# A change to a kernel

A Trainium2 kernel in raw Bass. Each change is traced through the code before it is run; then its result is given, and at the end why.

## The inputs

The reference program's inputs, by name, type and shape:

~~~text
x: float32 [16, 128, 256]
ctx_1024: float32 [16, 128, 256]
mask_BxS2_ff1: float32 [16, 128]
L0_xattn_Wq: float32 [256, 256]
L0_xattn_bq: float32 [256]
L0_xattn_Wk: float32 [256, 256]
L0_xattn_bk: float32 [256]
L0_xattn_Wv: float32 [256, 256]
L0_xattn_bv: float32 [256]
L0_xattn_Wo: float32 [256, 256]
L0_xattn_bo: float32 [256]
L0_ffn_Wr: float32 [256, 8]
L0_ffn_rb: float32 [8]
L0_ffn_W1: float32 [8, 256, 512]
L0_ffn_W2: float32 [8, 512, 256]
L0_ffn_W3: float32 [8, 256, 512]
L0_ffn_Ws1: float32 [256, 512]
L0_ffn_Ws2: float32 [512, 256]
L0_ffn_Ws3: float32 [256, 512]
L1_xattn_Wq: float32 [256, 256]
L1_xattn_bq: float32 [256]
L1_xattn_Wk: float32 [256, 256]
L1_xattn_bk: float32 [256]
L1_xattn_Wv: float32 [256, 256]
L1_xattn_bv: float32 [256]
L1_xattn_Wo: float32 [256, 256]
L1_xattn_bo: float32 [256]
L1_ffn_router_weight: float32 [16, 256]
L1_ffn_e_bias: float32 [16]
L1_ffn_gate_w: float32 [16, 128, 256]
L1_ffn_up_w: float32 [16, 128, 256]
L1_ffn_down_w: float32 [16, 256, 128]
L1_ffn_sh_gate_w: float32 [256, 256]
L1_ffn_sh_up_w: float32 [256, 256]
L1_ffn_sh_down_w: float32 [256, 256]
~~~

## The kernel

This version passes the check below. Parts that the changes do not touch are left out, as marked.

~~~python
from contextlib import ExitStack
import numpy as np
import concourse.bass as bass
from concourse import mybir
B, S, D = 16, 128, 256
HEADS, HD = 16, 16
P = 128
KT = D // P
BLK = 4
NBLK = B // BLK
TOK = B * S
N = BLK * S
GRP = 4
NG = HEADS // GRP
# ... lines 15 to 23 left out
TILES = (TOK * TOP0 + E0 * (TILE - 1)) // TILE
SHARED = UNITS - 2
BIG = 3.3895313892515355e38
def program(nc, x, ctxT, maskrow, tab_in, ident_in, aw, ab, arow, rw, rrow, fw, sort_in, sorted_x, sorted_y, out):
# ... lines 28 to 33 left out
    with ctx:
        def sb(stack, name, shape, dt):
            return stack.enter_context(nc.sbuf_tensor(name, shape, dt))
        def sem(name):
            return ctx.enter_context(nc.semaphore(name))
# ... lines 39 to 48 left out
        zero_col = sb(ctx, "zero_col", [P, 1], F32)
        rope_tab = sb(ctx, "rope_tab", [P, 2, 2, S], F32)
        zero_row = sb(ctx, "zero_row", [P, D], F32)
        first_row = sb(ctx, "first_row", [P, P], BF16)
        mask_b = sb(ctx, "mask_b", [P, B * S], BF16)
        bias_col = [sb(ctx, f"bias_col{l}", [P, 8], F32) for l in range(2)]
        bv_row = [sb(ctx, f"bv_row{l}", [P, D], F32) for l in range(2)]
        bo_row = [sb(ctx, f"bo_row{l}", [P, D], F32) for l in range(2)]
        NE, TOPS = [E0, E1], [TOP0, TOP1]
        route_w = [sb(ctx, f"route_w{l}", [P, KT, NE[l]], F32) for l in range(2)]
        route_wr = [sb(ctx, f"route_wr{l}", [P, KT, 2, NE[l]], F32R) for l in range(2)]
        route_b = [sb(ctx, f"route_b{l}", [P, NE[l]], F32) for l in range(2)]
# ... lines 61 to 70 left out
        at = ExitStack()
        ctx_raw = sb(at, "ctx_raw", [P, KT, N], F32)
        ctx_hi = sb(at, "ctx_hi", [P, KT, N], F32R)
        ctx_lo = sb(at, "ctx_lo", [P, KT, N], F32R)
        aw_hi = sb(at, "aw_hi", [P, 6, KT, D], F32R)
# ... lines 76 to 86 stand in the diff
        rden = sb(at, "rden", [P, 2, HEADS // 2], F32)
        o_raw = sb(at, "o_raw", [P, 2, HEADS // 2, VW], F32)
        o_sb = sb(at, "o_sb", [P, BLK, HEADS, HD], F32)
        oT_hi = sb(at, "oT_hi", [P, KT, N], F32R)
        oT_lo = sb(at, "oT_lo", [P, KT, N], F32R)
        st = ExitStack()
        prob = sb(st, "prob", [P, RING, N], F32)
        st.close()
        xn = sb(at, "xn", [P, 2, BLK, D], F32)
        aw_raw = sb(at, "aw_raw", [P, 2, KT * D], F32)
# ... lines 97 to 114 stand in the diff
        before_bf = sb(ft, "before_bf", [P, P], BF16)
        ones_bf = sb(ft, "ones_bf", [P, P], BF16)
        pick_bf = sb(ft, "pick_bf", [P, B + 1, E0], BF16)
        pos = sb(ft, "pos", [P, B, E0], F32)
# ... lines 119 to 123 left out
        cmp_t = sb(ft, "cmp_t", [P, TILES, E0], F32)
        of_tile = sb(ft, "of_tile", [P, TILES], F32)
        w_row = sb(ft, "w_row", [P, 2, TILES], F32)
        w_idx = sb(ft, "w_idx", [P, 2, TILES], I32)
# ... lines 128 to 133 stand in the diff
        s_vset = sem("s_vset")
        s_rope = sem("s_rope")
        s_wsplit = [sem(f"s_route_split{l}") for l in range(2)]
        def stage_sems(names, l):
            return {n: sem(f"{n}_{l}") for n in names}
        LN = {n: sem(n) for n in ("ln_stat", "ln_var", "ln_std", "ln_rstd", "ln_xn", "ln_T", "ln_hi", "ln_lo")}
        AT = [stage_sems(["aw_in0", "aw_in1", "kdma0", "kdma1", "aw_hi", "aw_lo", "ctx_in", "ctx_hi", "ctx_lo",
# ... lines 141 to 144 left out
        FF = [stage_sems(["w_in0", "w_in1", "w_hi", "w_lo", "up", "act", "hid", "hhi", "hlo", "y", "acc",
                          "route"], l) for l in range(2)]
        RT = {n: sem(n) for n in ("rlog", "rcopy", "rfun_in", "rfun")}
        TS = stage_sems(["const_in", "const", "pick", "rank", "idx", "xzero", "scatter", "w_in0", "w_in1", "w_hi", "w_lo",
                         "x_in0", "x_in1", "xT", "xhi", "xlo", "up", "act", "hid", "hhi", "hlo", "down", "ycopy",
                         "y_out0", "y_out1", "back0", "back1", "back2", "back3", "add"], "tile")
        PAIRS = TILES // 2
# ... lines 152 to 157 stand in the diff
        STEPS = 2 * NBLK
        def step_no(it, ls):
            return it * STEPS + ls
        def tile_no(it, ls, j, J):
            return it * (STEPS * J) + (ls * J + j)
# ... lines 163 to 186 stand in the diff
                        if b >= 2:
                            sp.wait_ge(a["score"], n * GROUPS + (b - 1) * NG)
                        for g2 in range(2):
                            for j in range(GRP):
                                rows = slice(64 * g2 + HD * j, 64 * g2 + HD * (j + 1))
# ... lines 192 to 198 stand in the diff
                        dst = sorted_x.rearrange("(p i r) d -> i p r d", p=P, i=2)[i]
                        sp.dma_start(dst, zero_row[:].unsqueeze(1).to_broadcast([P, TILES, D])).then_inc(TS["xzero"], 16)
                sp.wait_ge(a["kzero"], 2)
                with sp.Fori(0, NBLK - 1) as n:
                    sp.wait_ge(a["ctx_lo"], n + 1)
                    sp.dma_start(ctx_raw[:], ctxT[:, :, ds(n * N + N, N)]).then_inc(a["ctx_in"], 16)
                    keys(n)
                keys(NBLK - 1)
                sp.wait_ge(a["xadd"], 2 * NBLK)
                for par in range(2):
                    sp.dma_start(w_raw[:, par, 0:768 * J], fw[l][par + (0 if l else SHARED), :, :]).then_inc(f[f"w_in{par}"], 16)
# ... lines 210 to 249 left out
        def _(pool):
            def add_bias(m, bo, a):
                for n in range(NBLK):
                    pool.wait_ge(LN["ln_xn"], 4 * (NBLK * m + n) + 4)
                    rows = xres[:, BLK * n:BLK * (n + 1), :]
                    nc.gpsimd.tensor_tensor(rows, rows, bo[:].unsqueeze(1).to_broadcast([P, BLK, D]),
                                            ALU.add).then_inc(a["xbo"], 1)
            def split_unit(f, it, par, W):
                pool.wait_ge(f[f"w_in{par}"], it * 16 + 16)
                raw = w_raw[:, par, 0:W]
                nc.gpsimd.tensor_tensor(w_hi[par][:, 0:W], raw, zero_col[:].to_broadcast([P, W]),
                                        ALU.subtract).then_inc(f["w_hi"], 1)
# ... lines 262 to 279 stand in the diff
                    tile_weights(0, h)
                pool.wait_ge(TS["xzero"], 32)
                pool.wait_ge(LN["ln_xn"], 2 * B)
# ... lines 283 to 291 left out
                for q in range(2):
                    pool.wait_ge(TS[f"y_out{q}"], 16 * ((TILES + 1 - q) // 2))
# ... lines 294 to 299 stand in the diff
                        nc.gpsimd.indirect_dma_start(
                            out=xn_all[:, 8 * (n % 2) + 2 * (b % BLK) + r, :], out_offset=None, in_=sorted_y,
                            in_offset=bass.IndirectOffsetOnAxis(ap=place[:, r, b:b + 1], axis=0),
                            bounds_check=TILES * TILE - 1, oob_is_err=True).then_inc(TS[f"back{n}"], 16)
            nc.gpsimd.memset(first_row[:], 0.0).then_inc(s_set, 1)
            nc.gpsimd.memset(mask_b[:], 0.0).then_inc(s_set, 1)
            nc.gpsimd.memset(eps_col[:], EPS).then_inc(s_set, 1)
            nc.gpsimd.memset(zero_col[:], 0.0).then_inc(s_set, 1)
# ... lines 308 to 330 stand in the diff
                        rest = v32[:, h].rearrange("p b (h d) -> p (b h) d", h=HEADS)
                        pool.wait_ge(a["vhi"], m * 2 + (h + 1))
                        nc.gpsimd.tensor_tensor(rest, rest, parts[:, :, 0:16], ALU.subtract).then_inc(a["vres"], 1)
                        pool.wait_ge(a["vres"], m * 2 + (h + 1))
                        nc.gpsimd.tensor_tensor(parts[:, :, 18:34], rest,
                                                zero_col[:].unsqueeze(2).to_broadcast([P, 2 * HEADS, HD]),
                                                ALU.subtract).then_inc(a["vmid"], 1)
# ... lines 338 to 345 stand in the diff
                        pool.wait_ge(a["oadd"], n * 16 + (2 * c + 1))
                        nc.gpsimd.tensor_tensor(dst, dst, raw[:, :, 34:50], ALU.add).then_inc(a["oadd"], 1)
                        pool.wait_ge(a["oadd"], n * 16 + (2 * c + 2))
# ... lines 349 to 361 stand in the diff
                if l == 0:
                    sorting()
                    continue
# ... lines 365 to 369 left out
        def _(act):
            def ln_act(m, xn_of=lambda n, t: xn[:, n % 2, t, :]):
                for n in range(NBLK + 1):
                    if n < NBLK:
                        act.wait_ge(LN["ln_var"], 4 * (NBLK * m + n) + 4)
                        nc.scalar.activation(std[:, n, :], meanvar[:, n, :, 1], ACT.Sqrt,
                                             bias=eps_col[:]).then_inc(LN["ln_std"], 1)
                        act.wait_ge(LN["ln_rstd"], 2 * (NBLK * m + n) + 2)
                        for t in range(BLK):
                            nc.scalar.activation(xn_of(n, t), xres[:, BLK * n + t, :], ACT.Identity,
                                                 bias=shift[:, n, t:t + 1],
                                                 scale=rstd[:, n, t:t + 1]).then_inc(LN["ln_xn"], 1)
                    for k in range(KT if n else 0):
                        act.wait_ge(LN["ln_T"], 2 * (NBLK * m + n) + k - 1)
                        nc.scalar.activation(xT_hi[:, k, N * (n - 1):N * n], bank[2 * ((n - 1) % 2) + k][:],
                                             ACT.Copy).then_inc(LN["ln_hi"], 1)
            def tile_weights_high(it, s):
                act.wait_ge(TS[f"w_in{s % 2}"], (it * 2 + (s // 2 + 1)) * 16)
                if s == 2 and isinstance(it, int) and it == 0:
# ... lines 389 to 395 stand in the diff
                    act.wait_ge(TS["up"], it * 4 + (2 * q - 2))
                nc.scalar.activation(xsT_hi[:, q].rearrange("p k t -> p (k t)"), bank[4][:], ACT.Copy).then_inc(TS["xhi"], 1)
            def tile_out(it, q):
# ... lines 399 to 401 left out
                nc.scalar.activation(y_sb[:, q].rearrange("p c d -> p (c d)"), bank[5 + q][:], ACT.Copy).then_inc(TS["ycopy"], 1)
            def tile_step(it, s, ahead, more, first):
                act.wait_ge(TS["up"], it * 4 + (s + 1))
                nc.scalar.activation(act_sb[:, s % 2, :], bank[2 * (s % 2) + 1][:], ACT.Silu).then_inc(TS["act"], 1)
                if s % 2 == 0 and more:
                    tile_rows_high(it + s // 2, 1 - s // 2)
                act.wait_ge(TS["hid"], it * 4 + (s + 1))
                if not (first and s < 2):
                    act.wait_ge(TS["down"], it * 4 + (s - 1))
# ... lines 411 to 417 stand in the diff
                    else:
                        tile_out(it, 0)
            def experts(f, J, it, first, between=None):
                for ls in range(STEPS):
                    if between and ls >= STEPS - 2:
                        between(ls - (STEPS - 2))
                    for j in range(J):
# ... lines 425 to 430 left out
                            act.wait_ge(f["y"], (step_no(it, ls) - 1) * 2)
# ... lines 432 to 445 stand in the diff
                def unit_high(m, i):
                    if l == 1:
                        act.wait_ge(a["proj"], m * 4 + (i + 1))
                        if i >= 2:
                            act.wait_ge(a["qklo"], m * 4 + (i - 1))
                        nc.scalar.activation(qk[:, i % 2, :], bank[2 * (i % 2)][:], ACT.Identity,
                                             bias=bias_col[l][:, i:i + 1],
                                             scale=0.25 if i >= 2 else 1.0).then_inc(a["qk"], 1)
                    act.wait_ge(a["qk"], m * 4 + (i + 1))
                    dst = k_parts if i < 2 else q_parts
                    nc.scalar.activation(dst[:, 0, i % 2, :], qk[:, i % 2, :], ACT.Copy).then_inc(a["qkhi"], 1)
# ... lines 457 to 480 left out
                def attend(n, build):
# ... lines 482 to 499 left out
                    for k in range(KT):
                        act.wait_ge(a["oT"], n * 2 + (k + 1))
                        nc.scalar.activation(oT_hi[:, k, :], bank[4 + k][:], ACT.Copy).then_inc(a["ohi"], 1)
                    if build:
# ... lines 504 to 512 stand in the diff
                    attend(n, True)
                attend(NBLK - 1, False)
                ln_act(2 * l + 1, (lambda n, t: xn[:, n % 2, t, :]) if l else (lambda n, t: xn_all[:, BLK * n + t, :]))
# ... lines 516 to 518 left out
                nc.scalar.activation(logit[:, :, 0:E], prods[:, :, 0, :], ACT.Copy,
                                     scale=LOGIT_SCALE if l == 0 else 1.0).then_inc(RT["rcopy"], 1)
                act.wait_ge(RT["rfun_in"], l + 1)
                nc.scalar.activation(rt[1][:, :, 0:E], rt[1][:, :, 0:E],
# ... lines 523 to 528 stand in the diff
                    with act.Fori(0, PAIRS - 2) as pair:
                        for s in range(4):
# ... lines 531 to 545 stand in the diff
                    experts(f, J, it, False)
        @block.vector
        def _(dve):
            def ln_dve(m, ready):
                def statistics(n):
                    ready(n)
                    for t in range(BLK):
                        nc.vector.bn_stats(stats[:, n % 2, t, :], xres[:, BLK * n + t, :]).then_inc(LN["ln_stat"], 1)
                    for t in range(BLK):
                        dve.wait_ge(LN["ln_stat"], 4 * (NBLK * m + n) + t + 1)
                        nc.vector.bn_aggr(meanvar[:, n, t, :], stats[:, n % 2, t, :]).then_inc(LN["ln_var"], 1)
# ... lines 557 to 647 left out
            def sort_tokens(V, link, picked, weights):
# ... lines 649 to 677 left out
                link(V.tensor_reduce(of_tile[:], cmp_t[:], AX.X, ALU.add))
                link(V.tensor_scalar(of_tile[:], of_tile[:], float(E - 1), float(2 * P), ALU.min, ALU.mult))
                link(V.tensor_scalar(w_row[:, 0], of_tile[:], lane, None, ALU.add))
                link(V.tensor_scalar(w_row[:, 1], w_row[:, 0], float(P), None, ALU.add))
# ... lines 682 to 688 stand in the diff
                nc.vector.tensor_tensor(xsT_lo[:, q].rearrange("p k t -> p (k t)"), bank[4][:],
                                        xsT_hi[:, q].rearrange("p k t -> p (k t)").bitcast(F32),
                                        ALU.subtract).then_inc(TS["xlo"], 1)
            def tile_step(it, s, ahead, more):
                dve.wait_ge(TS["act"], it * 4 + (s + 1))
                nc.vector.tensor_tensor(hid[:, s % 2, :], bank[2 * (s % 2)][:], act_sb[:, s % 2, :],
                                        ALU.mult).then_inc(TS["hid"], 1)
                if s % 2 == 0 and more:
                    tile_rows_low(it + s // 2, 1 - s // 2)
                dve.wait_ge(TS["hhi"], it * 4 + (s + 1))
                nc.vector.tensor_tensor(hid_lo[:, s % 2, 0, :], hid[:, s % 2, :],
                                        hid_hi[:, s % 2, 0, :].bitcast(F32),
                                        ALU.subtract).then_inc(TS["hlo"], 1)
                if ahead:
                    tile_weights_low(it + s // 2, (s + 2) % 4)
            def tiles_back(n):
# ... lines 705 to 727 left out
            def experts(f, J, it, first, between=None):
                for ls in range(STEPS):
                    if between and ls >= STEPS - 2:
                        between(ls - (STEPS - 2))
                    for j in range(J):
                        t, r = tile_no(it, ls, j, J), (ls * J + j) % 2
                        dve.wait_ge(f["act"], t + 1)
                        nc.vector.tensor_tensor(hid[:, r, :], bank[2 * r][:], act_sb[:, r, :],
                                                ALU.mult).then_inc(f["hid"], 1)
# ... lines 737 to 739 left out
                        elif not first:
                            acc(f, it - 1, ls - 2 + STEPS, subs, False)
                        dve.wait_ge(f["hhi"], t + 1)
# ... lines 743 to 761 stand in the diff
                        dve.wait_ge(a["proj"], m * 4 + (i + 1))
                        if i >= 2:
                            dve.wait_ge(a["qklo"], m * 4 + (i - 1))
                        for c, dst in enumerate((qk, rope_b)):
                            nc.vector.scalar_tensor_tensor(
                                out=dst[:, r].rearrange("p (b s) -> p b s", b=BLK),
                                in0=bank[2 * r + c][:].rearrange("p (b s) -> p b s", b=BLK),
# ... lines 769 to 777 stand in the diff
                    nc.vector.tensor_tensor(dst[:, 1, r, :], qk[:, r, :], dst[:, 0, r, :].bitcast(F32),
                                            ALU.subtract).then_inc(a["qklo"], 1)
                def values(m):
                    for h in range(2):
                        dve.wait_ge(a["vps"], m * 2 + (h + 1))
                        nc.vector.tensor_tensor(v32[:, h], bank[h][:].rearrange("p (b d) -> p b d", b=2),
                                                bv_row[l][:].unsqueeze(1).to_broadcast([P, 2, D]),
                                                ALU.add).then_inc(a["v32"], 1)
                def shifted(n, i):
# ... lines 787 to 791 left out
                    if g % 2 == 0:
                        dve.wait_ge(a["max"], n * GROUPS + (i + 1))
                        nc.vector.tensor_tensor(prob[:, i % RING, :].rearrange("p (h t) -> p h t", h=GRP), grp,
                                                mx.unsqueeze(2).to_broadcast([P, GRP, S]),
                                                ALU.add).then_inc(a["sub"], 1)
                def denominators(n, c):
                    dve.wait_ge(a["ocopy"], n * 8 + (c + 1))
                    nc.vector.reciprocal(rden[:, c % 2, :], o_raw[:, c % 2, :, HD]).then_inc(a["rden"], 1)
                def attend(n, build):
                    for i in range(GROUPS):
                        if i + NG < GROUPS:
                            shifted(n, i + NG)
                        elif build:
                            unit_build(n + 1, i % NG)
# ... lines 806 to 815 stand in the diff
                        values(n + 1)
                    for k in range(KT):
                        dve.wait_ge(a["ohi"], n * 2 + (k + 1))
                        nc.vector.tensor_tensor(oT_lo[:, k, :], bank[4 + k][:], oT_hi[:, k, :].bitcast(F32),
                                                ALU.subtract).then_inc(a["olo"], 1)
# ... lines 821 to 824 left out
                    for h in range(2):
                        dve.wait_ge(a["wo"], n * 2 + (h + 1))
                        rows = xres[:, ds(n * BLK + 2 * h, 2), :] if not isinstance(n, int) else \
# ... lines 828 to 837 stand in the diff
                    attend(n, True)
                attend(NBLK - 1, False)
                ln_dve(2 * l + 1, lambda n: dve.wait_ge(a["xadd"], 2 * n + 2))
                dve.wait_ge(RT["rlog"], l + 1)
                route(l, f)
                if l == 0:
# ... lines 844 to 853 left out
                    left = TILES % 2
# ... lines 855 to 866 left out
        def _(pe):
            def ln_pe(m, xn_of=lambda n, t: xn[:, n % 2, t, :], then=lambda n: None):
                for n in range(NBLK):
                    pe.wait_ge(LN["ln_xn"], 4 * (NBLK * m + n) + 4)
                    if n >= 2:
                        pe.wait_ge(LN["ln_lo"], 2 * (NBLK * m + n) - 2)
                    for k in range(KT):
                        for t in range(BLK):
                            last = nc.tensor.transpose(bank[2 * (n % 2) + k][:, P * t:P * (t + 1)],
                                                       xn_of(n, t)[:, P * k:P * (k + 1)], ident[:])
                        last.then_inc(LN["ln_T"], 1)
                    if n >= 1:
                        then(n - 1)
                then(NBLK - 1)
# ... lines 881 to 968 left out
            def tile_step(it, s, turn, ahead, first):
                if s % 2 == 0 and turn:
                    tile_turn(it + s // 2, 1 - s // 2)
                if ahead:
                    tile_up(it + (s + 1) // 4, (s + 1) % 4, first and s < 3)
                tile_down(it, s, first)
            def experts(l, f, J, it, first, final):
                for ls in range(STEPS):
                    if ls + 1 < STEPS:
                        up(l, f, J, it, ls + 1, first)
# ... lines 979 to 992 stand in the diff
                    if i == 0:
                        pe.wait_ge(a["ctx_lo"], m + 1)
                    if i >= 2:
                        pe.wait_ge(a["qk"], m * 4 + (i - 1))
                    elif not first:
                        pe.wait_ge(a["exp"], (m - 1) * GROUPS + (14 + 2 * i))
                    for c, w in enumerate(UNIT_W[l][i]):
                        def wt(part):
                            return lambda k: part[:, w, k, P * (i % 2):P * (i % 2 + 1)]
                        if i < 2:
                            right = (lambda k: ctx_hi[:, k, :], lambda k: ctx_lo[:, k, :])
                        else:
                            right = (lambda k: xT_hi[:, k, block_cols(m)], lambda k: xT_lo[:, k, block_cols(m)])
# ... lines 1006 to 1012 stand in the diff
                                        (lambda k: ctx_hi[:, k, rows], lambda k: ctx_lo[:, k, rows]),
                                        (lambda k: aw_hi[:, V_W[l], k, :], lambda k: aw_lo[:, V_W[l], k, :]))
                        if b % 2:
                            last.then_inc(a["vps"], 1)
                def scores(n, i):
                    b, g = divmod(i, NG)
                    if i == 0:
                        pe.wait_ge(a["qklo"], n * 4 + 4)
                        pe.wait_ge(a["v32"], n * 2 + 2)
                    if b >= 1 and g % 2 == 0:
                        pe.wait_ge(a["sub"], n * 8 + (i - NG) // 2 + 1)
# ... lines 1024 to 1061 left out
                def attend(n, build):
# ... lines 1063 to 1085 left out
                    for b in range(BLK):
                        rows = slice(P * b, P * (b + 1))
                        last = products(bank[6 + b // 2][:, D * (b % 2):D * (b % 2 + 1)],
                                        (lambda k: oT_hi[:, k, rows], lambda k: oT_lo[:, k, rows]),
# ... lines 1090 to 1098 stand in the diff
                    attend(n, True)
                attend(NBLK - 1, False)
                E = NE[l]
                def router(n):
                    pe.wait_ge(LN["ln_lo"], 2 * (NBLK * (2 * l + 1) + n + 1))
# ... lines 1104 to 1118 left out
                if l == 0:
# ... lines 1120 to 1129 left out
                    left = TILES % 2
# ... lines 1131 to 1140 left out
def kernel(**inputs):
# ... lines 1142 to 1147 left out
    def flat(w):
# ... lines 1149 to 1152 left out
    arrays["ctxT"] = tiles(a["ctx_1024"].reshape(TOK, D).T)
# ... lines 1154 to 1179 left out
    def unit(linear, gated, out):
        return np.concatenate([flat(linear), flat(gated), flat(out)], axis=1)
# ... lines 1182 to 1202 left out
~~~

## The check

Each version is built for the chip and then run in the instruction-level simulator with its race detector on. The run must end, and the outputs must be finite and agree with the reference within bounds. A version can fail by a data race, a semaphore race, a deadlock, NaN or inf, wrong values, a read of memory that it has not written, or a refusal by the build. The simulator fills memory that was never written with NaN and refuses most reads of bytes that still belong to an earlier tile. The race detector takes semaphore waits and drains, with what follows from them, as order. Queue order serves between TensorE's matmuls and transposes, except in the row-tile case below; on another engine it does not order a compute instruction's write after an earlier compute instruction's read, whatever the distance. It also counts as data races, when nothing orders them, two engines on one PSUM bank and 32-partition quadrant, reads included; two matmuls from different row tiles of one tiling mode into one bank and quadrant; and two Pool instructions in which different Q7 cores both read or both write the same 16 partitions, the cores being counted from each operand's start partition. A wait on an engine's compute instruction covers its earlier compute instructions. Most reads of SBUF or PSUM bytes last written under another tensor's name are refused, padding included.

## Change 1, to the kernel above

~~~diff
--- before.py
+++ after.py
@@ -76,11 +76,11 @@
         aw_lo = sb(at, "aw_lo", [P, 6, KT, D], F32R)
         rope_b = sb(at, "rope_b", [P, 2, N], F32)
         qk = sb(at, "qk", [P, 2, N], F32)
-        q_parts = sb(at, "q_parts", [P, 2, KT, N], F32R)
         k_parts = sb(at, "k_parts", [P, 2, KT, N], F32R)
         kexp = [sb(at, f"kexp{i}", [P, 2, NG, GRP, S], F32R) for i in range(2)]
         v32 = sb(at, "v32", [P, 2, 2, D], F32)
         v_parts = sb(at, "v_parts", [P, BLK, HEADS, VW], BF16)
+        q_parts = sb(at, "q_parts", [P, 2, KT, N], F32R)
         probT_hi = sb(at, "probT_hi", [P, RINGT, N], F16)
         probT_lo = sb(at, "probT_lo", [P, RINGT, N], F16)
         nmax = sb(at, "nmax", [P, 2, HEADS], F32)
@@ -97,18 +97,19 @@
         mask_f = xn[0:1].rearrange("p a b d -> p (a b d)")
         at.close()
         ft = ExitStack()
-        w_raw = sb(ft, "w_raw", [P, 2, 1536], F32)
+        w_raw = sb(ft, "w_raw", [P, 4, 1536], F32)
         w_hi = [sb(ft, f"w_hi{i}", [P, 1536], F32R) for i in range(2)]
+        y_sb = sb(ft, "y_sb", [P, 2, 2, D], F32)
         w_lo = [sb(ft, f"w_lo{i}", [P, 1536], F32R) for i in range(2)]
-        y_sb = sb(ft, "y_sb", [P, 2, 2, D], F32)
-        xn_all = sb(ft, "xn_all", [P, B, D], F32)
         w_hi4 = [sb(ft, f"w_hi{i}", [P, 1536], F32R) for i in (2, 3)] + w_hi
         w_lo4 = [sb(ft, f"w_lo{i}", [P, 1536], F32R) for i in (2, 3)] + w_lo
+        w_raw4 = [w_raw[:, i, :] for i in (2, 3, 0, 1)]
         xs = sb(ft, "xs", [P, 2, 2, D], F32)
         xsT_hi = sb(ft, "xsT_hi", [P, 2, KT, TILE], F32R)
         xsT_lo = sb(ft, "xsT_lo", [P, 2, KT, TILE], F32R)
         act_sb = sb(ft, "act_sb", [P, 2, N], F32)
         hid = sb(ft, "hid", [P, 2, N], F32)
+        xn_all = sb(ft, "xn_all", [P, B, D], F32)
         hid_hi = sb(ft, "hid_hi", [P, 2, 2, N], F32R)
         hid_lo = sb(ft, "hid_lo", [P, 2, 2, N], F32R)
         sort_c = sb(ft, "sort_c", [P, P + E0 + E0 * E0 + TILES + 1], F32)
@@ -128,6 +129,7 @@
         ft.close()
         bank = [ctx.enter_context(nc.psum_tensor(f"bank{i}", [P, 512], F32)) for i in range(8)]
         s_in = sem("s_in")
+        s_first = sem("s_first")
         s_x = sem("s_x")
         s_store = sem("s_store")
         s_set = sem("s_set")
@@ -152,6 +154,8 @@
         NW = [6, 4]
         JT = [2, 1]
         V_W, O_W = [4, 2], [5, 3]
+        W_ORDER = [[2, 3, 4, 0, 1, 5], [1, 2, 0, 3]]
+        KV_WEIGHTS = [3, 2]
         UNIT_W = [[(2, 3), (2, 3), (0, 1), (0, 1)], [(1,), (1,), (0,), (0,)]]
         GROUPS = BLK * NG
         HALF = UNITS // 2
@@ -163,24 +167,36 @@
         block = ctx.enter_context(nc.Block())
         @block.sync
         def _(sp):
+            sp.dma_start(ctx_raw[:], ctxT[:, :, 0:N]).then_inc(AT[0]["ctx_in"], 16)
+            sp.dma_start(aw_raw[:, 0, :], aw[0][:, W_ORDER[0][0], :]).then_inc(AT[0]["aw_in0"], 16)
+            sp.dma_start(aw_raw[:, 1, :], aw[0][:, W_ORDER[0][1], :]).then_inc(AT[0]["aw_in1"], 16)
+            sp.dma_start(rope_tab[:], tab_in).then_inc(s_first, 16)
+            sp.dma_start(bias_col[0][:], ab[0]).then_inc(s_first, 16)
+            sp.dma_start(bv_row[0][:], arow[0][0:1, :].to_broadcast([P, D])).then_inc(s_first, 16)
             sp.dma_start(xres[:], x.rearrange("b s d -> s b d")).then_inc(s_x, 16)
             sp.dma_start(ident[:], ident_in).then_inc(s_in, 16)
-            sp.dma_start(rope_tab[:], tab_in).then_inc(s_in, 16)
             sp.dma_start(mask_f, maskrow).then_inc(s_in, 16)
-            for l in range(2):
-                sp.dma_start(bias_col[l][:], ab[l]).then_inc(s_in, 16)
-                sp.dma_start(bv_row[l][:], arow[l][0:1, :].to_broadcast([P, D])).then_inc(s_in, 16)
-                sp.dma_start(bo_row[l][:], arow[l][1:2, :].to_broadcast([P, D])).then_inc(s_in, 16)
-                sp.dma_start(route_w[l][:], rw[l]).then_inc(s_in, 16)
-                sp.dma_start(route_b[l][:], rrow[l].to_broadcast([P, NE[l]])).then_inc(s_in, 16)
+            def later_constants():
+                sp.dma_start(bo_row[0][:], arow[0][1:2, :].to_broadcast([P, D])).then_inc(s_in, 16)
+                sp.dma_start(bias_col[1][:], ab[1]).then_inc(s_in, 16)
+                sp.dma_start(bv_row[1][:], arow[1][0:1, :].to_broadcast([P, D])).then_inc(s_in, 16)
+                sp.dma_start(bo_row[1][:], arow[1][1:2, :].to_broadcast([P, D])).then_inc(s_in, 16)
+                for l in range(2):
+                    sp.dma_start(route_w[l][:], rw[l]).then_inc(s_in, 16)
+                    sp.dma_start(route_b[l][:], rrow[l].to_broadcast([P, NE[l]])).then_inc(s_in, 16)
             for l in range(2):
                 a, f, J = AT[l], FF[l], JT[l]
                 if l > 0:
                     sp.wait_ge(TS["ycopy"], TILES)
-                for w in range(NW[l]):
-                    if w >= 2:
-                        sp.wait_ge(a["aw_lo"], w - 1)
-                    sp.dma_start(aw_raw[:, w % 2, :], aw[l][:, w, :]).then_inc(a[f"aw_in{w % 2}"], 16)
+                    sp.dma_start(ctx_raw[:], ctxT[:, :, 0:N]).then_inc(a["ctx_in"], 16)
+                for i, w in enumerate(W_ORDER[l]):
+                    if l == 0 and i < 2:
+                        continue
+                    if i >= 2:
+                        sp.wait_ge(a["aw_lo"], i - 1)
+                    sp.dma_start(aw_raw[:, i % 2, :], aw[l][:, w, :]).then_inc(a[f"aw_in{i % 2}"], 16)
+                if l == 0:
+                    later_constants()
                 def keys(n):
                     sp.wait_ge(a["qklo"], n * 4 + 2)
                     for b in range(BLK):
@@ -192,7 +208,6 @@
                                 src = k_parts[rows, :, :, b * S:(b + 1) * S]
                                 dst = kexp[b % 2][rows, :, g2::2, j, :]
                                 sp.dma_start(dst.bitcast(F32), src.bitcast(F32)).then_inc(a[f"kdma{b % 2}"], 16)
-                sp.dma_start(ctx_raw[:], ctxT[:, :, 0:N]).then_inc(a["ctx_in"], 16)
                 if l == 0:
                     sp.wait_ge(s_set, 6)
                     for i in range(2):
@@ -262,18 +277,24 @@
                 pool.wait_ge(f["w_hi"], it * 2 + par + 1)
                 nc.gpsimd.tensor_tensor(w_lo[par][:, 0:W], w_raw[:, par, 0:W],
                                         w_hi[par][:, 0:W].bitcast(F32), ALU.subtract).then_inc(f["w_lo"], 1)
+            def context_low(a, m):
+                pool.wait_ge(a["ctx_hi"], m + 1)
+                nc.gpsimd.tensor_tensor(ctx_lo[:], ctx_raw[:], ctx_hi[:].bitcast(F32),
+                                        ALU.subtract).then_inc(a["ctx_lo"], 1)
             def sorting():
                 pool.wait_ge(TS["const_in"], 16)
                 nc.gpsimd.tensor_copy(before_bf[:], sort_c[:, 0:P]).then_inc(TS["const"], 1)
                 nc.gpsimd.memset(ones_bf[:], 1.0).then_inc(TS["const"], 1)
                 pool.wait_ge(TS["idx"], 1)
                 def tile_weights(j, h):
-                    if j == 0:
+                    if j == 1:
                         pool.wait_ge(FF[0]["w_lo"], 2)
-                    else:
-                        pool.wait_ge(TS["w_lo"], 2 * j + h - 1)
+                    elif j > 1:
+                        pool.wait_ge(TS["w_lo"], 2 * j + h - 3)
+                    if j:
+                        pool.wait_ge(TS["w_hi"], 2 * j + h - 1)
                     nc.gpsimd.indirect_dma_start(
-                        out=w_raw[:, h, :], out_offset=None, in_=fw[0].rearrange("u p c -> (u p) c"),
+                        out=w_raw4[2 * (j % 2) + h], out_offset=None, in_=fw[0].rearrange("u p c -> (u p) c"),
                         in_offset=bass.IndirectOffsetOnAxis(ap=w_idx[:, h, j:j + 1], axis=0),
                         bounds_check=2 * E0 * P - 1, oob_is_err=True).then_inc(TS[f"w_in{h}"], 16)
                 for h in range(2):
@@ -294,6 +315,8 @@
                 pool.wait_ge(TS["scatter"], 16 * 2 * B)
                 for b in range(B):
                     n = b // BLK
+                    if b == BLK:
+                        context_low(AT[1], 0)
                     for r in range(2):
                         if n >= 2:
                             pool.wait_ge(TS["add"], 8 * (n - 2) + 2 * (b % BLK) + r + 1)
@@ -308,23 +331,14 @@
             pool.wait_ge(s_set, 4)
             nc.gpsimd.memset(first_row[0:1, :], 1.0).then_inc(s_set, 1)
             nc.gpsimd.memset(zero_row[:], 0.0).then_inc(s_set, 1)
-            pool.wait_ge(s_in, 16 * 13)
-            for l in range(2):
+            def split_routers():
+              for l in range(2):
                 nc.gpsimd.tensor_copy(route_wr[l][:, :, 0, :], route_w[l][:]).then_inc(s_wsplit[l], 1)
                 pool.wait_ge(s_wsplit[l], 1)
                 nc.gpsimd.tensor_tensor(route_wr[l][:, :, 1, :], route_w[l][:],
                                         route_wr[l][:, :, 0, :].bitcast(F32), ALU.subtract).then_inc(s_wsplit[l], 1)
             for l in range(2):
                 a, f = AT[l], FF[l]
-                if l == 0:
-                    for i in range(2):
-                        nc.gpsimd.memset(kexp[i][:].bitcast(F32), 0.0).then_inc(a["kzero"], 1)
-                nc.gpsimd.memset(v_parts[:, :, :, HD:HD + 2], 1.0).then_inc(a["vones"], 1)
-                add_bias(2 * l, bo_row[l], a)
-                def context_low(m):
-                    pool.wait_ge(a["ctx_hi"], m + 1)
-                    nc.gpsimd.tensor_tensor(ctx_lo[:], ctx_raw[:], ctx_hi[:].bitcast(F32),
-                                            ALU.subtract).then_inc(a["ctx_lo"], 1)
                 def value_parts(m):
                     for h in range(2):
                         parts = v_parts[:, 2 * h:2 * h + 2].rearrange("p b h w -> p (b h) w")
@@ -338,8 +352,14 @@
                         pool.wait_ge(a["vmid"], m * 2 + (h + 1))
                         nc.gpsimd.tensor_tensor(parts[:, :, 34:50], rest, parts[:, :, 18:34],
                                                 ALU.subtract).then_inc(a["vlo"], 1)
-                def outputs(n):
+                def rotate(m, i):
+                    pool.wait_ge(s_rope, m * 8 + 2 * (i + 1))
+                    nc.gpsimd.tensor_tensor(qk[:, i % 2, :], qk[:, i % 2, :], rope_b[:, i % 2, :], ALU.add).then_inc(a["qk"], 1)
+                def outputs(n, build):
                     for c in range(2 * BLK):
+                        if build and l == 0:
+                            for i in {4: (0,), 5: (1, 2), 6: (3,)}.get(c, ()):
+                                rotate(n + 1, i)
                         raw, dst = o_raw[:, c % 2], o_sb[:, c // 2, 8 * (c % 2):8 * (c % 2) + 8, :]
                         pool.wait_ge(a["ocopy"], n * 8 + (c + 1))
                         nc.gpsimd.tensor_tensor(dst, raw[:, :, 0:16], raw[:, :, 18:34], ALU.add).then_inc(a["oadd"], 1)
@@ -349,13 +369,27 @@
                         pool.wait_ge(a["rden"], n * 8 + (c + 1))
                         nc.gpsimd.tensor_tensor(dst, dst, rden[:, c % 2].unsqueeze(2).to_broadcast([P, 8, HD]),
                                                 ALU.mult).then_inc(a["o"], 1)
-                context_low(0)
+                if l == 0:
+                    context_low(a, 0)
+                if l == 0:
+                    rotate(0, 0)
+                    rotate(0, 1)
+                nc.gpsimd.memset(v_parts[:, :, :, HD:HD + 2], 1.0).then_inc(a["vones"], 1)
                 value_parts(0)
+                if l == 0:
+                    for i in range(2):
+                        nc.gpsimd.memset(kexp[i][:].bitcast(F32), 0.0).then_inc(a["kzero"], 1)
+                    pool.wait_ge(s_in, 16 * 10)
+                    split_routers()
+                add_bias(2 * l, bo_row[l], a)
+                if l == 0:
+                    rotate(0, 2)
+                    rotate(0, 3)
                 with pool.Fori(0, NBLK - 1) as n:
-                    context_low(n + 1)
-                    outputs(n)
+                    context_low(a, n + 1)
+                    outputs(n, True)
                     value_parts(n + 1)
-                outputs(NBLK - 1)
+                outputs(NBLK - 1, False)
                 pool.wait_ge(a["xadd"], 2 * NBLK)
                 for par in range(2):
                     split_unit(f, 0, par, 768 * JT[l])
@@ -389,7 +423,7 @@
                     act.wait_ge(FF[0]["y"], STEPS * 2)
                 elif not (isinstance(it, int) and it == 0):
                     act.wait_ge(TS["down"], it * 4 + s - 3)
-                nc.scalar.activation(w_hi4[s][:], w_raw[:, s % 2, :], ACT.Copy).then_inc(TS["w_hi"], 1)
+                nc.scalar.activation(w_hi4[s][:], w_raw4[s], ACT.Copy).then_inc(TS["w_hi"], 1)
             def tile_rows_high(it, q):
                 act.wait_ge(TS["xT"], it * 2 + (q + 1))
                 if not (isinstance(it, int) and it == 0):
@@ -411,7 +445,7 @@
                 nc.scalar.activation(hid_hi[:, s % 2, 0, :], hid[:, s % 2, :],
                                      ACT.Copy).then_inc(TS["hhi"], 1)
                 if ahead:
-                    tile_weights_high(it + s // 2, (s + 2) % 4)
+                    tile_weights_high(it + (s + 3) // 4, (s + 3) % 4)
                 if s % 2 == 0 and not (first and s == 0):
                     if s == 0:
                         tile_out(it - 1, 1)
@@ -432,14 +466,13 @@
                         nc.scalar.activation(hid_hi[:, ls % 2, j, :], hid[:, (ls * J + j) % 2, :],
                                              ACT.Copy).then_inc(f["hhi"], 1)
             act.wait_ge(s_set, 5)
-            act.wait_ge(s_vset, 2)
             for l in range(2):
                 a, f, J = AT[l], FF[l], JT[l]
-                for w in range(NW[l]):
-                    act.wait_ge(a[f"aw_in{w % 2}"], 16 * (w // 2 + 1))
-                    nc.scalar.activation(aw_hi[:, w].rearrange("p k d -> p (k d)"), aw_raw[:, w % 2, :],
-                                         ACT.Copy).then_inc(a["aw_hi"], 1)
-                ln_act(2 * l)
+                def weights_high(steps):
+                    for i in steps:
+                        act.wait_ge(a[f"aw_in{i % 2}"], 16 * (i // 2 + 1))
+                        nc.scalar.activation(aw_hi[:, W_ORDER[l][i]].rearrange("p k d -> p (k d)"), aw_raw[:, i % 2, :],
+                                             ACT.Copy).then_inc(a["aw_hi"], 1)
                 def context_high(m):
                     act.wait_ge(a["ctx_in"], m * 16 + 16)
                     nc.scalar.activation(ctx_hi[:], ctx_raw[:], ACT.Copy).then_inc(a["ctx_hi"], 1)
@@ -504,9 +537,21 @@
                         for g in range(NG):
                             exps(n + 1, g)
                 context_high(0)
-                for i in range(4):
-                    unit_high(0, i)
+                weights_high(range(KV_WEIGHTS[l]))
+                unit_high(0, 0)
+                unit_high(0, 1)
                 values_high(0)
+                weights_high(range(KV_WEIGHTS[l], NW[l]))
+                if l == 1:
+                    for i in range(2):
+                        flat = kexp[i][:].rearrange("p c g h t -> p (c g h t)")
+                        nc.scalar.activation(flat, zero_col[:].to_broadcast([P, 2 * NG * GRP * S]),
+                                             ACT.Copy).then_inc(AT[1]["kzero"], 1)
+                ln_act(2 * l)
+                if l == 1:
+                    act.wait_ge(s_vset, 2)
+                unit_high(0, 2)
+                unit_high(0, 3)
                 for g in range(NG):
                     exps(0, g)
                 with act.Fori(0, NBLK - 1) as n:
@@ -523,6 +568,7 @@
                                      ACT.Exp if l == 0 else ACT.Sigmoid).then_inc(RT["rfun"], 1)
                 if l == 0:
                     experts(f, J, 0, True, lambda s: tile_weights_high(0, s))
+                    tile_weights_high(0, 2)
                     tile_rows_high(0, 0)
                     for s in range(4):
                         tile_step(0, s, True, True, True)
@@ -531,15 +577,11 @@
                             tile_step(pair + 1, s, True, True, False)
                     left = TILES % 2
                     for s in range(4):
-                        tile_step(PAIRS - 1, s, s < 2 or left, s == 0 or left, False)
+                        tile_step(PAIRS - 1, s, s < 1 + 2 * left, s == 0 or left, False)
                     if left:
                         for s in range(2):
                             tile_step(PAIRS, s, False, False, False)
                     tile_out(*divmod(TILES - 1, 2))
-                    for i in range(2):
-                        flat = kexp[i][:].rearrange("p c g h t -> p (c g h t)")
-                        nc.scalar.activation(flat, zero_col[:].to_broadcast([P, 2 * NG * GRP * S]),
-                                             ACT.Copy).then_inc(AT[1]["kzero"], 1)
                     continue
                 experts(f, J, 0, True)
                 with act.Fori(1, HALF) as it:
@@ -682,7 +724,7 @@
                 V.tensor_copy(w_idx[:], w_row[:]).then_inc(TS["idx"], 1)
             def tile_weights_low(it, s):
                 dve.wait_ge(TS["w_hi"], it * 4 + (s + 1))
-                nc.vector.tensor_tensor(w_lo4[s][:], w_raw[:, s % 2, :], w_hi4[s][:].bitcast(F32),
+                nc.vector.tensor_tensor(w_lo4[s][:], w_raw4[s], w_hi4[s][:].bitcast(F32),
                                         ALU.subtract).then_inc(TS["w_lo"], 1)
             def tile_rows_low(it, q):
                 dve.wait_ge(TS["xhi"], it * 2 + (q + 1))
@@ -743,19 +785,20 @@
                         nc.vector.tensor_tensor(hid_lo[:, ls % 2, j, :], hid[:, r, :],
                                                 hid_hi[:, ls % 2, j, :].bitcast(F32),
                                                 ALU.subtract).then_inc(f["hlo"], 1)
-            dve.wait_ge(s_in, 16 * 13)
-            dve.wait_ge(s_set, 4)
-            nc.vector.tensor_scalar(mask_b[0:1, :], mask_f, 1.0, -BIG, ALU.not_equal, ALU.mult).then_inc(s_vset, 1)
-            nc.vector.tensor_scalar(bias_col[1][:, 2:4], bias_col[1][:, 2:4], 0.25, None, ALU.mult).then_inc(s_vset, 1)
-            dve.wait_ge(s_x, 16)
+            def first_constants():
+                dve.wait_ge(s_in, 16 * 10)
+                dve.wait_ge(s_set, 4)
+                nc.vector.tensor_scalar(mask_b[0:1, :], mask_f, 1.0, -BIG, ALU.not_equal, ALU.mult).then_inc(s_vset, 1)
+                nc.vector.tensor_scalar(bias_col[1][:, 2:4], bias_col[1][:, 2:4], 0.25, None, ALU.mult).then_inc(s_vset, 1)
             for l in range(2):
                 a, f, J = AT[l], FF[l], JT[l]
-                for w in range(NW[l]):
-                    dve.wait_ge(a["aw_hi"], w + 1)
-                    nc.vector.tensor_tensor(aw_lo[:, w].rearrange("p k d -> p (k d)"), aw_raw[:, w % 2, :],
-                                            aw_hi[:, w].rearrange("p k d -> p (k d)").bitcast(F32),
-                                            ALU.subtract).then_inc(a["aw_lo"], 1)
-                ln_dve(2 * l, tiles_back if l else lambda n: None)
+                def weights_low(steps):
+                    for i in steps:
+                        w = W_ORDER[l][i]
+                        dve.wait_ge(a["aw_hi"], i + 1)
+                        nc.vector.tensor_tensor(aw_lo[:, w].rearrange("p k d -> p (k d)"), aw_raw[:, i % 2, :],
+                                                aw_hi[:, w].rearrange("p k d -> p (k d)").bitcast(F32),
+                                                ALU.subtract).then_inc(a["aw_lo"], 1)
                 def unit_build(m, i):
                     r = i % 2
                     if l == 0:
@@ -769,9 +812,6 @@
                                 scalar=bias_col[l][:, 4 * c + i:4 * c + i + 1],
                                 in1=rope_tab[:, i // 2, c].unsqueeze(1).to_broadcast([P, BLK, S]),
                                 op0=ALU.add, op1=ALU.mult).then_inc(s_rope, 1)
-                        dve.wait_ge(s_rope, m * 8 + 2 * (i + 1))
-                        nc.vector.tensor_tensor(qk[:, r, :], qk[:, r, :], rope_b[:, r, :],
-                                                ALU.add).then_inc(a["qk"], 1)
                 def unit_low(m, i):
                     r, dst = i % 2, k_parts if i < 2 else q_parts
                     dve.wait_ge(a["qkhi"], m * 4 + (i + 1))
@@ -806,10 +846,10 @@
                         dve.wait_ge(a["phi"], n * GROUPS + (i + 1))
                         nc.vector.tensor_tensor(probT_lo[:, i % RINGT, :], bank[4 + i % 2][:],
                                                 probT_hi[:, i % RINGT, :], ALU.subtract).then_inc(a["plo"], 1)
+                        if i >= 5 and i % 2 == 1:
+                            denominators(n, (i - 5) // 2)
                         if i + NG >= GROUPS and build:
                             unit_low(n + 1, i % NG)
-                        if i >= 5 and i % 2 == 1:
-                            denominators(n, (i - 5) // 2)
                     denominators(n, 6)
                     denominators(n, 7)
                     if build:
@@ -828,10 +868,21 @@
                             xres[:, n * BLK + 2 * h:n * BLK + 2 * h + 2, :]
                         nc.vector.tensor_tensor(rows, bank[6 + h][:].rearrange("p (b d) -> p b d", b=2), rows,
                                                 ALU.add).then_inc(a["xadd"], 1)
-                for i in range(4):
+                weights_low(range(KV_WEIGHTS[l]))
+                if l == 0:
+                    dve.wait_ge(s_first, 16 * 3)
+                for i in range(2):
                     unit_build(0, i)
                     unit_low(0, i)
                 values(0)
+                weights_low(range(KV_WEIGHTS[l], NW[l]))
+                if l == 0:
+                    first_constants()
+                    dve.wait_ge(s_x, 16)
+                ln_dve(2 * l, tiles_back if l else lambda n: None)
+                for i in range(2, 4):
+                    unit_build(0, i)
+                    unit_low(0, i)
                 for g in range(NG):
                     shifted(0, g)
                 with dve.Fori(0, NBLK - 1) as n:
@@ -979,14 +1030,8 @@
                     elif not final:
                         up(l, f, J, it + 1, 0, False)
                     down(f, J, it, ls, first)
-            pe.wait_ge(s_in, 16 * 13)
             for l in range(2):
                 a, f, J = AT[l], FF[l], JT[l]
-                ln_pe(2 * l)
-                pe.wait_ge(LN["ln_lo"], 2 * NBLK * (2 * l + 1))
-                pe.wait_ge(a["aw_lo"], NW[l])
-                pe.wait_ge(s_vset, 2)
-                pe.wait_ge(s_set, 5)
                 def block_cols(n):
                     return slice(n * N, n * N + N) if isinstance(n, int) else ds(n * N, N)
                 def unit(m, i, first):
@@ -1006,7 +1051,10 @@
                         last = products(bank[2 * (i % 2) + c][:], (wt(aw_hi), wt(aw_lo)), right)
                     last.then_inc(a["proj"], 1)
                 def values(m):
-                    pe.wait_ge(a["qk"], m * 4 + 3)
+                    if isinstance(m, int) and m == 0:
+                        pe.wait_ge(a["qk"], 1)
+                    else:
+                        pe.wait_ge(a["qk"], m * 4 + 3)
                     for b in range(BLK):
                         rows = slice(P * b, P * (b + 1))
                         last = products(bank[b // 2][:, D * (b % 2):D * (b % 2 + 1)],
@@ -1090,9 +1138,20 @@
                                         (lambda k: aw_hi[:, O_W[l], k, :], lambda k: aw_lo[:, O_W[l], k, :]))
                         if b % 2:
                             last.then_inc(a["wo"], 1)
-                for i in range(4):
-                    unit(0, i, True)
+                pe.wait_ge(a["aw_lo"], KV_WEIGHTS[l])
+                unit(0, 0, True)
+                unit(0, 1, True)
                 values(0)
+                pe.wait_ge(a["v32"], 2)
+                pe.wait_ge(a["qk"], 2)
+                pe.wait_ge(s_in, 16 * 10)
+                ln_pe(2 * l)
+                pe.wait_ge(LN["ln_lo"], 2 * NBLK * (2 * l + 1))
+                pe.wait_ge(a["aw_lo"], NW[l])
+                pe.wait_ge(s_vset, 2)
+                pe.wait_ge(s_set, 5)
+                unit(0, 2, True)
+                unit(0, 3, True)
                 for g in range(NG):
                     scores(0, g)
                 with pe.Fori(0, NBLK - 1) as n:
~~~

### Trace

1. Hunks in diff order.
- `q_parts` moves behind `v_parts`.
- `w_raw` doubles to four 1536-wide slots, `y_sb` and `xn_all` move, and `w_raw4` is added.
- `s_first`, `W_ORDER` and `KV_WEIGHTS` are new.
- SP loads the context, two weights and three constants first. Ten loads remain on `s_in`.
- Pool: `context_low` is hoisted, `tile_weights` gets new waits, `context_low(AT[1], 0)` enters the back gathers, `rotate` takes over the rope add, and the prologue is reordered.
- ACT: high weight copies run one step further ahead, K/V work goes before LN, and the `kexp` zeroing moves.
- DVE: split prologue, no rope add, and `denominators` before `unit_low`.
- PE: units 0, 1 and values go before LN.

2. Layout in bytes per partition. In `at`: ctx tiles 0-12288, `aw_hi` to 24576, `aw_lo` to 36864, `rope_b` to 40960, `qk` to 45056, `k_parts` to 53248, `kexp` to 86016, `v32` to 90112. With VW=50 (the last slice is 34:50), `v_parts` runs to 96512 and `q_parts` to 104704. In `ft`, taking TILE=256: `w_raw` 0-24576, `w_hi` to 36864, `y_sb` to 40960, `w_lo` to 53248, the extra pairs to 77824, `xs` to 81920, `xsT` to 90112, `act_sb` and `hid` to 98304, `xn_all` to 114688.

3. Does early layer 1 work overwrite `xn_all` before `tiles_back` reads it? `v_parts` ends at 96512, below 98304. Only `q_parts` and later tensors overlap. `unit_high(0, 2)` follows `ln_act(2)`, which waits on statistics taken after the back adds, so `xn_all` is safe. `y_sb` lies under `rope_b`, unused in layer 1, so outstanding `y_out` DMAs meet no writer.

4. Can layer 1 context and weights land on live tile weights? SP waits `TS["ycopy"], TILES`. The last ycopy follows the last down, whose matmuls follow every w_lo. `aw_lo` covers `w_hi[0..1]`, and that order covers their readers too. ACT's `kexp` zeroing covers `w_hi4[0..1]`, `w_lo4[0..1]`, `xs` and `xsT_hi`. It follows `unit_high(0, 0)`, which waits on proj from PE after the tile phase.

5. The sort tiles in `ft` shift up by 12288; `place`, which gathers 2 and 3 still use while `ln_act` writes `xn`, stands in `ctx` and does not shift. `hid_lo` now ends at 131072, and the sort tiles follow in a few KiB. `xn` starts at about 120384 + 2048*RINGT. RINGT and some sort tiles are left out, so an overlap is neither shown nor excluded.

6. Tile weight ring. Tile j half h goes to `w_raw4[2*(j%2)+h]`: j=0 uses w_raw[2..3], j=1 uses w_raw[0..1]. At j=1 `FF[0]["w_lo"], 2` protects the shared unit's raw data. At j=2,h=0 the w_lo wait is 1, which frees tile 0 half 0. The w_hi wait `2*j + h - 1` is 3, meaning tile 1 half 0 was consumed. Thus only one DMA per `w_in{h}` is in flight, as the Trainium skill's DMA page asks. For j=22,h=1 the waits are 42 and 44, both correct.

7. ACT copy order: (0,0), (0,1), (0,2), then steps give (0,3), (1,0), (1,1), (1,2), (1,3). At step (it,0) the copy (it,3) waits down 4*it, which is the previous round's last down. That down needs only hhi and hlo of step (it-1,3), already produced. In the tail with left=1, s<3 gives (P-1,3), (P,0), (P,1). With left=0, s<1 gives only (P-1,3). Neither skips nor adds a copy. The Pool tile loop is left out.

8. Start counts. `s_first` has three DMAs and its wait is 48. `s_in` has ident, mask, four rows and four router loads: ten, wait 160. Each is waited only at its total. SP issues `later_constants` after aw_lo 4, and DVE reaches that without s_in. W_ORDER[0][:3] = 2,3,4 covers units 0, 1 and V_W 4. W_ORDER[1][:2] = 1,2 covers unit weight 1 and V_W 2.

9. PSUM. PE values(0) writes banks 0 and 1 after qk 1. `rotate` waits s_rope 2, so both DVE reads of those banks are done. In layer 1 the ACT read itself gives qk. `ln_pe` reuses banks 0-3 after v32 2 and qk 2. Units 2 and 3 follow the full ln_lo. Layer 1 unit 0 follows aw_lo 2, which puts ACT and DVE past their tile-phase bank reads.

10. Rope buffers. unit_build(0,2) rewrites qk[0] and rope_b[0] after qklo 1. That required qkhi, then qk, then Pool's rotate. At m=1, i=0 the proj wait passes through PE scores, which waited qklo 4. The operands are SBUF on Pool from partition 0, so no core overlap or PSUM operand arises.

11. Layer 1 cycle? Pool issues back0, then context_low waits ctx_hi, which ACT gives straight after `tile_out`. DVE's K/V work then completes, and `tiles_back` follows. Pool's n=2 gathers wait TS add from `tiles_back(0)`, with nothing circular in the printed lines. Pool's vones comes after sorting; whether `values_high` waits on it is left out.

12. Steady attend. At i=12, unit_low 0 needs rotate 0, which Pool reaches once rden 4 is given (denominator 3, at i=11). At i=13 `denominators(n, 4)` now precedes unit_low 1, so Pool passes c=4 and rotates 1 and 2. At i=15 denominator 5 precedes unit_low 3, so c=5 finishes and rotate 3 runs. The reorder matches the map {4, 5, 6}. ACT must issue ocopy c=5 before unit_high(n+1,3), since that copy waits on rotate 3. Those ACT lines are left out, so this cycle remains possible but is not shown.

13. Mask and bias. `mask_f` is read in `first_constants`, before LN writes `xn`. ACT's column 0 and 1 bias reads in layer 1 come long after s_in; columns 2 and 3 wait s_vset 2. `prob` over `aw_raw` is written after scores, which followed aw_lo NW.

14. Forecast: no printed line breaks an order. The riskiest new access is Pool's in-place add on `qk`, closed by the s_rope wait and the qk-qkhi-qklo chain. The residue is a hang through unseen ACT order, or an overlap of sort data with `xn`. A pass is the likelier outcome.

Verdict before the run: it passes the check (chance of passing: 69 in 100).

### Result

The version passed the check.

## Why change 1 passed

A near version failed with a data race:

~~~text
RaceCondition: Single-core race (core 0)
WRITE(qk) without proper synchronization with prior op WRITE(xn_all) that updates back0_tile to 16, but this WRITE only waited on back0_tile >= 0. The prior op is SDMA packets on SWDGE queue 0 (qPoolDynamic) engines 0,1,2,3,4,5,6,7,8,9,10,11,12,13,14,15 (#78 on engine 0).
Prior Instruction I-987 :  PL DMACopy out=[dt.float32@xn_all_set:[[4096, 128], [1, 256]]] in=[dt.float32@sorted_y_set:[[256, 5888], [1, 256]], dt.int32@place_set:[[32, 128], [1, 1]], R[Pool_val_5887_985]] queue=qPoolDynamic mode=Copy oob_is_err=True cce_op=AluOpType.bypass single_packet=False ant_dge_precooked=False  update:S[back0_tile]+=16
[cut]
~~~

From that version to this one:

~~~diff
--- before.py
+++ after.py
@@ -77,9 +77,9 @@
         rope_b = sb(at, "rope_b", [P, 2, N], F32)
         qk = sb(at, "qk", [P, 2, N], F32)
-        q_parts = sb(at, "q_parts", [P, 2, KT, N], F32R)
         k_parts = sb(at, "k_parts", [P, 2, KT, N], F32R)
         kexp = [sb(at, f"kexp{i}", [P, 2, NG, GRP, S], F32R) for i in range(2)]
         v32 = sb(at, "v32", [P, 2, 2, D], F32)
         v_parts = sb(at, "v_parts", [P, BLK, HEADS, VW], BF16)
+        q_parts = sb(at, "q_parts", [P, 2, KT, N], F32R)
         probT_hi = sb(at, "probT_hi", [P, RINGT, N], F16)
         probT_lo = sb(at, "probT_lo", [P, RINGT, N], F16)
@@ -101,5 +101,4 @@
         w_hi = [sb(ft, f"w_hi{i}", [P, 1536], F32R) for i in range(2)]
         y_sb = sb(ft, "y_sb", [P, 2, 2, D], F32)
-        xn_all = sb(ft, "xn_all", [P, B, D], F32)
         w_lo = [sb(ft, f"w_lo{i}", [P, 1536], F32R) for i in range(2)]
         w_hi4 = [sb(ft, f"w_hi{i}", [P, 1536], F32R) for i in (2, 3)] + w_hi
@@ -111,4 +110,5 @@
         act_sb = sb(ft, "act_sb", [P, 2, N], F32)
         hid = sb(ft, "hid", [P, 2, N], F32)
+        xn_all = sb(ft, "xn_all", [P, B, D], F32)
         hid_hi = sb(ft, "hid_hi", [P, 2, 2, N], F32R)
         hid_lo = sb(ft, "hid_lo", [P, 2, 2, N], F32R)
~~~

Layer 1 now does its context, K and V work before `ln_dve(2 * l, tiles_back ...)`, so `qk`, `k_parts`, `kexp`, `v32` and `v_parts` can be written while Pool's gathers are still filling `xn_all`. No wait in the printed lines orders the two. They are kept apart by address.

In this version `xn_all` stands after `hid`, at bytes 98304 to 114688 of each partition, and the early tensors end with `v_parts` at 96512. `q_parts` (96512 to 104704) does overlap `xn_all`, but it is written only by units 2 and 3, after `ln_act`, whose statistics follow `tiles_back`.

In the near version `xn_all` stood after `y_sb`, at 40960 to 57344, and `qk` at 40960 to 45056. The first gathers land in its first 8192 bytes. The message names I-987 writing `xn_all` with `back0_tile` against a write of `qk` that waited for `back0_tile >= 0`. The writer is likely ACT's layer 1 `unit_high(0, 0)`.

Both moves are needed: with `q_parts` left before `k_parts`, `v_parts` would lie at 98304 to 104704, on `xn_all` again (not run). The rule, from the check and the message, is that a DMA write and another write to the same bytes need a semaphore wait, or a drain that covers the first, between them.

On a chip. No chip run of this version is shown, and a pass in the simulator leaves that open.

The trace in hindsight. Step 3 decided it, with the byte sums of step 2: `v_parts` ends at 96512, below 98304, and `q_parts` waits for the layer norm. That is exactly the separation the near version lacked. The last step names Pool's add on `qk` as the riskiest access; the near run points instead to the overlap closed in step 3. The pass settles, for the simulator, the doubts left open on unprinted lines: the sort data against `xn` in step 5, the Pool tile loop in step 7, `vones` in step 11 and the ACT `ocopy` order in step 12.

To carry over. When work is moved ahead of a wait and its buffers share bytes with another stack's tensors, add up both layouts in bytes and check each early-written tensor against every DMA destination still in flight.
